# A change to a kernel

A Trainium2 kernel in raw Bass. Each change is traced through the code before it is run; then its result is given, and at the end why.

## The inputs

The reference program's inputs, by name, type and shape:

~~~text
x: float32 [32, 128, 128]
ctx_1024: float32 [32, 120, 128]
fside_BxSxS2_0: float32 [32, 128, 120]
mask_BxSxS2_ik1: int32 [32, 128, 120]
mask_1x1xSxS2_bk1: bool [1, 1, 128, 120]
g_xattn: float32 [2]
g_ffn: float32 [2]
L0_xattn_wq_k: float32 [128, 128]
L0_xattn_wq_b: float32 [128]
L0_xattn_wk_k: float32 [128, 128]
L0_xattn_wk_b: float32 [128]
L0_xattn_wv_k: float32 [128, 128]
L0_xattn_wv_b: float32 [128]
L0_xattn_wo_k: float32 [128, 128]
L0_xattn_wo_b: float32 [128]
L0_ffn_Wg: float32 [128, 8]
L0_ffn_W1: float32 [8, 128, 512]
L0_ffn_b1: float32 [8, 512]
L0_ffn_W2: float32 [8, 512, 128]
L0_ffn_b2: float32 [8, 128]
L1_xattn_w_q: float32 [128, 128]
L1_xattn_b_q: float32 [128]
L1_xattn_w_k: float32 [128, 128]
L1_xattn_b_k: float32 [128]
L1_xattn_w_v: float32 [128, 128]
L1_xattn_b_v: float32 [128]
L1_xattn_w_o: float32 [128, 128]
L1_xattn_b_o: float32 [128]
L1_ffn_Wg: float32 [8, 128]
L1_ffn_W1: float32 [8, 512, 128]
L1_ffn_b1: float32 [8, 512]
L1_ffn_Wo: float32 [128, 256]
L1_ffn_bo: float32 [128]
~~~

## The kernel

This version passes the check below. Parts that the changes do not touch are left out, as marked.

~~~python
from contextlib import ExitStack
import concourse.bass as bass
from concourse import mybir
B, S, S2, D = 32, 128, 120, 128
H = 16
DH = D // H
E = 8
HID0 = 512
HID1 = 256
TOPK = 2
TOKENS = B * S
CAP = -(-TOKENS * TOPK * 105 // (E * 100))
SLOTS = E * CAP
CB = 4
NCH = B // CB
CT = CB * S
CK = CB * S2
RING = 3
RING_Y = 8
PAIRS = H // 2
HALF = 64
SLOT_ROWS = 6 * DH
SHIFT_ROW = SLOT_ROWS
# ... lines 24 to 26 left out
SCALE = 1.0 / float(DH) ** 0.5
# ... lines 28 to 41 left out
RING_O = 8
# ... lines 43 to 50 left out
PAIRS_E = E // 2
R_UP, R_SG, R_GA, R_ACC = 3, 3, 4, 3
UNITS = B * PAIRS_E
class Waits:
    def __init__(self, eng):
        self.eng, self.stood = eng, {}
    def wait_ge(self, sem, value):
        if value > self.stood.get(sem.name, 0):
            self.stood[sem.name] = value
# ... lines 60 to 78 stand in the diff
SLOTS_ALL = after_slot(NCH - 1) + 29
def step_count(n, k):
    return n * ROUTE_STEPS + k if n < NCH else NCH * ROUTE_STEPS + (n - NCH) * WEIGH_STEPS + k
def flamingo(nc, t, out, scratch):
    top = ExitStack()
    def sem(name):
        return top.enter_context(nc.semaphore(name))
    def sems(name, n):
        return [sem(f"{name}{k}_") for k in range(n)]
# ... lines 88 to 124 left out
    vx = sb(top, "v_spread", [S2, 2, 4 * 128])
# ... lines 126 to 198 left out
    atts = (att0, att1)
    q_dram, k_dram, s_dram, den_dram, inv_dram = (scratch[n] for n in ("q", "k", "shift", "den", "inv"))
# ... lines 201 to 204 left out
    ld_first, ld_w, ld_rows = sem("ld_first"), sem("ld_w"), sems("ld_rows", 2)
    const, kop_zero, spread0, spread1 = sem("const"), sem("kop_zero"), sem("spread0"), sem("spread1")
    spare_in, ones_in = sem("spare_rows"), sems("ones_row", RING)
    cols_done, tanh_done, bo_done, run0 = sem("cols"), sem("tanh"), sem("bo"), sem("r_run0")
    ln_stats, ln_aggr, ln_pow, ln_rstd = sems("ln_stats", 2), sems("ln_aggr", 2), sems("ln_pow", 2), sems("ln_rstd", 2)
    ln_norm, ln_T, ln_Tout = sems("ln_norm", 2), sems("ln_T", 2), sems("ln_Tout", 2)
    mm_q, q_proj, q_part, q_left, q_out, q_in = sem("mm_q"), sem("q_proj"), sem("q_part"), sem("q_left"), sem("q_out"), sems("q_in", RING)
    mm_k, k_proj, k_part, k_left, k_out, k_in = sem("mm_k"), sem("k_proj"), sem("k_part"), sem("k_left"), sem("k_out"), sems("k_in", RING)
    x_bias, mm_v, v_done = sem("x_bias"), sem("mm_v"), sem("v_rows")
    mask_in, neg_done, group_in = sem("mask"), sem("neg"), sems("group", 2)
    score, row_max, shift_0, shift_part = sem("score"), sem("row_max"), sem("shift_0"), sem("shift_part")
# ... lines 216 to 222 stand in the diff
    gather, combine, ld_bo1, vbo_done = sems("gather", RING_Y), sem("combine"), sem("ld_bo1"), sem("f_bo")
    c_exp, f_xT, xT_out, xT_in, ld_last, f_less, ld_b1 = sem("c_exp"), sem("f_xT"), sem("xT_out"), sems("xT_in", 2), sems("ld_last", 2), sem("f_less"), sem("ld_b1")
    ld_f1, not_last_done, f_wh, f_wl, f_xh, f_xl = sem("ld_f1"), sem("not_last"), sem("f_wh"), sem("f_wl"), sem("f_xh"), sem("f_xl")
    f_up, f_sig, f_gated, f_sum, f_total = sem("f_up"), sem("f_sig"), sem("f_gated"), sem("f_sum"), sem("f_total")
    f_turn, f_gT, f_out, f_x, out_sem = sem("f_turn"), sem("f_gT"), sem("f_out"), sem("f_x"), sem("out")
# ... lines 228 to 244 left out
    def order_by_half(a):
        return a.rearrange("p (t i) -> p i t", i=2)
    def shift_parts_of(l, U, j):
        by_part = atts[l].sparts[:, U % 2].rearrange("p s h -> p (s h)").rearrange("p (i s t) -> p i s t", i=2, s=3)
        return by_part[:, :, j, :]
# ... lines 250 to 261 left out
    def tensor_program(pe):
        on = Waits(pe)
# ... lines 264 to 314 left out
        def turn_shift(l, i):
            U = l * B + i
            bank = misc(("s", U), shift_To, U + 1)[0:3 * H, 0:S // 2].bitcast(BF16)
            on.wait_ge(shift_part, 2 * U + 2)
            pe.transpose(bank, atts[l].sparts[:, U % 2].rearrange("p s h -> p (s h)"), ident_b).then_inc(shift_T, 1)
# ... lines 320 to 332 left out
        def weighted_sums(l, i):
# ... lines 334 to 336 left out
            on.wait_ge(v_spread, (l + 1) * U - l * B + 1 + l)
            on.wait_ge(spread1, 4)
            on.wait_ge(o_raw, U)
            if l == 0:
                on.wait_ge(gate_v, 2 * U + 2)
                on.wait_ge(gate_p, 2 * U + 2)
                for g in range(4):
                    for j in range(4):
                        h, rows = 4 * j + g, slice(32 * j, 32 * j + 32)
                        pe.matmul(sums[rows], vx[:, k2, h * 32:(h + 1) * 32], atts[0].expG[:, k2, h, :], start=(g == 0), stop=(g == 3), skip_group_check=True)
                for g in range(4):
                    for j in range(4):
                        h, rows = 4 * j + g, slice(32 * j, 32 * j + 32)
                        ins = pe.matmul(others[rows], onesx[:, g, :], expT[:, k2, h, :], start=False, stop=(g == 3), skip_group_check=True)
# ... lines 351 to 360 stand in the diff
            C = l * NCH + c
            bank = misc(("o", C), x_new, C + 1)
            on.wait_ge(o_T, C + 1)
            for b in range(CB):
                for k in range(l + 1):
                    ins = pe.matmul(bank[:, b * D:(b + 1) * D], atts[l].oT[:, k, (CB * c + b) % RING_O, :], wo[:, l + k, :], start=(k == 0), stop=(k == l))
            ins.then_inc(mm_o, 1)
        def gate_logits(n):
            bank = misc(("gate", n), rt, step_count(n, 1))
# ... lines 370 to 373 left out
        def ranks(n):
# ... lines 375 to 382 left out
        def behind(l, s):
            for P in range(1, NCH + 2):
                o, at = s - start_slot(P), prep_at(P)
# ... lines 386 to 464 left out
        def ups1(w):
            i, c, b, p = of_unit(w)
            rows = slice(b * S, (b + 1) * S)
# ... lines 468 to 494 left out
        def expert1(w):
            i_turn, i_down = row_behind(w, 1, 3), row_behind(w, 2, 1)
            if i_turn is not None:
                turn1(i_turn)
            if i_down is not None:
                down1(i_down)
            if w < UNITS:
                ups1(w)
# ... lines 503 to 512 left out
    def scalar_program(act):
        on = Waits(act)
        def normalise_rows(who, n, c):
# ... lines 516 to 524 left out
            for b in range(CB):
                act.activation(xn[:, slot, b, :], x[:, c * CB + b, :], ACT.Identity, bias=r_s[:, 3, b:b + 1], scale=r_s[:, 2, b:b + 1]).then_inc(ln_norm[who], 1)
        def take_turned(who, n):
            on.wait_ge(ln_T[who], n + 1)
            if who == 0:
                on.wait_ge(mm_q, n)
            else:
                on.wait_ge(mm_gate, n)
            if who and n >= NCH:
                on.wait_ge(not_last_done, 1)
                on.wait_ge(xT_out, 16 * (n - NCH))
                act.activation(xTs[:, :], ps[:, bank_of[("T", who, n)], :], ACT.Identity, bias=ident[:, D - 1:D], scale=not_last[:, 0:1]).then_inc(f_xT, 1)
            act.copy(xnT[:, who, :], ps[:, bank_of[("T", who, n)], :]).then_inc(ln_Tout[who], 1)
        def take_projected(k, C):
            l = C // NCH
            f, p, dram_out, part, left = split_of(k, C)
            on.wait_ge(mm_k if k else mm_q, C + 1)
            on.wait_ge(cols_done, 2)
            on.wait_ge(left, 2 * C)
            act.activation(f, ps[:, bank_of[("k" if k else "q", C)], 0:CK if k else CT], ACT.Identity, bias=cols[:, 2 * l + k:2 * l + k + 1],
                           scale=1.0 if k else SCALE).then_inc(k_proj if k else q_proj, 1)
        def part0(k, C):
            f, p, dram_out, part, left = split_of(k, C)
            on.wait_ge(k_proj if k else q_proj, C + 1)
            on.wait_ge(dram_out, 48 * C)
            act.copy(p[:, 0, :], f).then_inc(part, 1)
        def part1(k, C):
            f, p, dram_out, part, left = split_of(k, C)
            on.wait_ge(left, 2 * C + 1)
            act.copy(p[:, 1, :], f).then_inc(part, 1)
        def make_gates():
# ... lines 556 to 568 stand in the diff
            on.wait_ge(shift_out[U % 2], 16 * (U // 2))
            act.copy(atts[l].spT[:, U % 2, :], ps[0:3 * H, bank_of[("s", U)], 0:S // 2].bitcast(BF16)).then_inc(shift_To, 1)
            on.wait_ge(shift_To, U + 1)
            if l:
                on.wait_ge(shift_in[U % 4], 32 * (U // 4))
            act.dma_start(s_dram[i], atts[l].spT[:, U % 2, :]).then_inc(shift_out[U % 2], 16)
        def exps(l, i, r):
            U = l * B + i
# ... lines 577 to 579 left out
            act.activation(atts[l].expT[:, k2, 4 * r:4 * r + 4, :], ps[0:S2, T_BANKS[G % 3], :].rearrange("p (h q) -> p h q", h=4), ACT.Exp).then_inc(exp_done, 1)
        def spread_v(l, i):
            U, (c, b) = l * B + i, divmod(i, CB)
            dst, v = vx[:, i % 2, :], v_rows[:, c % 2, b, :]
            rows = list(dst.ap[0])
            on.wait_ge(v_done, l * NCH + c + 1)
            on.wait_ge(spread0, 2)
            on.wait_ge(av, U - 1)
            if l == 0:
# ... lines 589 to 608 stand in the diff
                        part1(1, C)
# ... lines 610 to 619 stand in the diff
                        part1(0, C)
            for j in range(NCH):
# ... lines 622 to 629 stand in the diff
                if l == 1 and o == POST["exp"]:
                    on.wait_ge(rt, step_count(n, 8))
                    act.activation(cw[:, 1], cw[:, 0], ACT.Exp).then_inc(c_exp, 1)
                    act.activation(csum[:, 1, :], csum[:, 0, :], ACT.Exp).then_inc(c_exp, 1)
        def attention(l):
            if l == 0:
                take_projected(1, 0)
# ... lines 637 to 639 left out
            take_turned(0, l * NCH)
            if l == 0:
                make_gates()
            take_projected(0, l * NCH)
            part0(0, l * NCH)
# ... lines 645 to 656 stand in the diff
                    take_sums(l, i - LAG_AV)
                behind(l, s)
        def e_high(n):
# ... lines 660 to 662 left out
            act.copy(xeh[:, n % 2, 0:w], ps[:, TURN_BANKS[n % 2], 0:w]).then_inc(e_T_high, 1)
        def e_gelus(n):
# ... lines 665 to 667 left out
            for q in range(NC0):
                on.wait_ge(e_up, NC0 * n + q + 1)
                act.activation(hT[:, n % 2, q, 0:w], ps[:, H_BANKS[q], 0:w], ACT.Gelu_apprx_tanh, bias=b1[:, e_, q:q + 1]).then_inc(e_gelu, 1)
# ... lines 671 to 676 left out
        def high_weights(e_):
# ... lines 678 to 680 left out
            act.copy(vh[:, e_, :], vw[:, e_, :]).then_inc(f_wh, 1)
        def high_rows(c):
            on.wait_ge(xT_in[c % 2], 16 * (c // 2 + 1))
            on.wait_ge(f_up, 2 * PAIRS_E * CB * (c - 1))
            act.copy(xh[:, c % 2, :], xT1[:, c % 2, :]).then_inc(f_xh, 1)
        def expert1(w):
            i, c, b, p = of_unit(w)
            if w == 0:
                high_rows(0)
                high_weights(0)
                high_weights(1)
            if w < PAIRS_E - 1:
                high_weights(2 * w + 2)
                high_weights(2 * w + 3)
            if b == 1 and p == 0 and c + 1 < NCH:
                high_rows(c + 1)
            if w < UNITS:
                on.wait_ge(f_up, 2 * w + 2)
                on.wait_ge(f_gated, 2 * (w - R_SG) + 2)
                up = ps[:, 2 * (w % R_UP):2 * (w % R_UP) + 2, HID1:2 * HID1]
                act.activation(sg[:, w % R_SG, :].rearrange("p (k n) -> p k n", k=2), up, ACT.Sigmoid).then_inc(f_sig, 1)
            i_turn = row_behind(w, 1, 3)
            if i_turn is not None:
                on.wait_ge(f_turn, i_turn + 1)
                on.wait_ge(f_out, i_turn - 1)
# ... lines 706 to 715 stand in the diff
            expert1(w)
    def vector_program(dve):
        on = Waits(dve)
        def stat_rows(who, n, l, c):
# ... lines 720 to 722 left out
            else:
                on.wait_ge(x_new, l * NCH + c + 1)
# ... lines 725 to 731 left out
        def rstd(who, n):
# ... lines 733 to 739 left out
            dve.scalar_tensor_tensor(r, t_, 1.5, y, ALU.add, ALU.mult).then_inc(ln_rstd[who], 1)
            on.wait_ge(ln_rstd[who], 4 * n + 3)
            dve.scalar_tensor_tensor(m_r, m_v[:, :, 0], -1.0, r, ALU.mult, ALU.mult).then_inc(ln_rstd[who], 1)
        def take_v(C):
            l = C // NCH
            on.wait_ge(mm_v, C + 1)
            on.wait_ge(v_spread, CB * (C - 1) if C <= NCH else B + 2 * CB * (C - 1 - NCH))
            dve.tensor_tensor(v_rows[:, C % 2], ps[0:S2, bank_of[("v", C)], :].rearrange("p (b d) -> p b d", b=CB),
                              bv[0:S2, l:l + 1, :].broadcast_to([S2, CB, D]), ALU.add).then_inc(v_done, 1)
        def maxima(l, i, r):
            U = l * B + i
            G = 4 * U + r
            on.wait_ge(score, G + 1)
            on.wait_ge(shift_part, 2 * U - 2)
            dve.tensor_reduce(atts[l].shift[:, U % 2, 4 * r:4 * r + 4], ps[:, S_BANKS[G % 2], 0:4 * S2].rearrange("p (h k) -> p h k", h=4),
                              AX_X, ALU.max, negate=True).then_inc(row_max, 1)
        def gate(l, i, p):
# ... lines 757 to 763 left out
        def invert(l, c):
            C, a = l * NCH + c, atts[l]
            on.wait_ge(den_in[C % 2], 16 * (C // 2 + 1))
            on.wait_ge(inv_out, 16 * (C - 1))
            dve.reciprocal(a.inv[:, c % 2, :], a.den[:, c % 2, :]).then_inc(inverse, 1)
        def scale(l, c):
            C, a = l * NCH + c, atts[l]
            lo = (CB * c) % RING_O
            on.wait_ge(o_raw, l * B + CB * (c + 1))
            if l == 0:
                on.wait_ge(inv_in[c % 2], 16 * (c // 2 + 1))
# ... lines 775 to 781 stand in the diff
            C = l * NCH + c
            xs = x[:, c * CB:(c + 1) * CB, :]
            on.wait_ge(mm_o, C + 1)
            on.wait_ge(x_bias, CB * (C + 1))
            dve.scalar_tensor_tensor(xs, ps[:, bank_of[("o", C)], :].rearrange("p (b d) -> p b d", b=CB), tg_x[:, l:l + 1], xs, ALU.mult, ALU.add).then_inc(x_new, 1)
        def take_logits(n):
            on.wait_ge(mm_gate, n + 1)
            on.wait_ge(rt, step_count(n, 0))
            dve.tensor_copy(lg[:], ps[:, bank_of[("gate", n)], 0:CB * E].rearrange("p (b e) -> p b e", b=CB)).then_inc(rt, 1)
# ... lines 791 to 799 left out
        def one_hot(n):
# ... lines 801 to 807 left out
        def choose_sum(n):
            dve.tensor_tensor(gate_e[:, 0, :], mx8[:, :, 1], mx8[:, :, 0], ALU.subtract).then_inc(rt, 1)
            on.wait_ge(rt, step_count(n, 6))
            dve.tensor_tensor(oh_b[:], oh[:, 0], oh[:, 1], ALU.add).then_inc(rt, 1)
        def take_ranks(n):
            on.wait_ge(mm_rank, n + 1)
            for j in range(TOPK):
                dve.tensor_tensor(prod[:, j], oh[:, j], ps[:, bank_of[("rank", n)], 0:CB * E].rearrange("p (b e) -> p b e", b=CB), ALU.mult).then_inc(rt, 1)
        def positions(n):
            on.wait_ge(rt, step_count(n, 10))
            dve.tensor_reduce(pos[:], prod[:], AX_X, ALU.add).then_inc(rt, 1)
            dve.tensor_reduce(tot_f[:], oh_b[:].rearrange("p b e -> p e b"), AX_X, ALU.add).then_inc(rt, 1)
            on.wait_ge(r_exp, n + 1)
            dve.tensor_scalar(gate_e[:, 2, :], gate_e[:, 1, :], 1.0, None, ALU.add).then_inc(rt, 1)
            on.wait_ge(rt, step_count(n, 11))
            dve.tensor_scalar(keep[:], pos[:], float(CAP), None, ALU.is_lt).then_inc(rt, 1)
            dve.scalar_tensor_tensor(dest[:], ixf[:], float(CAP), pos[:], ALU.mult, ALU.add).then_inc(rt, 1)
            on.wait_ge(rt, step_count(n, 12))
            dve.tensor_tensor(run_f[:], run_f[:], tot_f[:], ALU.add).then_inc(rt, 1)
            on.wait_ge(rt, step_count(n, 13))
            dve.reciprocal(gate_e[:, 0, :], gate_e[:, 2, :]).then_inc(rt, 1)
        def slots(n):
# ... lines 830 to 832 left out
            dve.tensor_scalar(tmp[:], keep[:], -SKIP, SKIP, ALU.mult, ALU.add).then_inc(rt, 1)
# ... lines 834 to 838 left out
            dve.tensor_tensor(slot_put[:, :, sl], dest[:], tmp[:], ALU.add).then_inc(rt, 1)
# ... lines 840 to 849 left out
        def combination(c):
# ... lines 851 to 854 left out
            dve.tensor_reduce(csum[:, 2, :], cw[:, 1], AX_X, ALU.add).then_inc(rt, 1)
            on.wait_ge(rt, step_count(n, 9))
            dve.scalar_tensor_tensor(csum[:, 2, :], csum[:, 2, :], EPS_GATE, csum[:, 1, :], ALU.mult, ALU.add).then_inc(rt, 1)
            on.wait_ge(rt, step_count(n, 10))
            dve.tensor_scalar(csum[:, 2, :], csum[:, 2, :], 1.0, None, ALU.add).then_inc(rt, 1)
# ... lines 860 to 863 left out
            dve.tensor_tensor(cw[:, 3], cw[:, 2], oh[:, 0], ALU.add).then_inc(rt, 1)
            on.wait_ge(rt, step_count(n, 14))
            dve.tensor_tensor(comb[:, c], cw[:, 3], inverse, ALU.mult).then_inc(rt, 1)
        def add_bo(c):
            n = NCH + c
            on.wait_ge(rt, step_count(n, 15))
            dve.tensor_reduce(csum[:, 0, :], comb[:, c], AX_X, ALU.add).then_inc(rt, 1)
# ... lines 871 to 873 left out
            for b in range(CB):
                ins = dve.scalar_tensor_tensor(x[:, c * CB + b, :], vbo[:], csum[:, 0, b:b + 1], x[:, c * CB + b, :], ALU.mult, ALU.add)
            ins.then_inc(rt, 1)
        def add_y(i):
            on.wait_ge(gather[i % RING_Y], 32 * (i // RING_Y + 1))
            dve.scalar_tensor_tensor(x[:, i, :], got[:, i % RING_Y, 0, :], slot_w[:, 0, i:i + 1], x[:, i, :], ALU.mult, ALU.add).then_inc(combine, 1)
            on.wait_ge(combine, 2 * i + 1)
            dve.scalar_tensor_tensor(x[:, i, :], got[:, i % RING_Y, 1, :], slot_w[:, 1, i:i + 1], x[:, i, :], ALU.mult, ALU.add).then_inc(combine, 1)
        def early(l, s):
# ... lines 883 to 888 stand in the diff
                    invert(l, c)
                if s - out_slot(c) == OUT["scale"]:
                    scale(l, c)
            for P in range(1, NCH):
                o, C, at = s - start_slot(P), l * NCH + P, prep_at(P)
                if l == 1 and P == 2 and -5 <= o < -1:
                    add_y(CB * P + o + 5)
                if l == 1 and P > 2 and o in (-8, -6, -4, -2):
                    add_y(CB * P + (o + 8) // 2)
                if o == at["stat"]:
                    stat_rows(0, C, l, P)
                if o == at["rstd"]:
                    rstd(0, C)
            for j in range(NCH):
                o, n = s - after_slot(j), l * NCH + j
                if o == POST["stat"]:
# ... lines 905 to 912 stand in the diff
                    one_hot(n)
                    if l == 0:
                        choose_sum(n)
# ... lines 916 to 923 stand in the diff
                        slots(n)
                else:
                    if o == POST["weigh"]:
                        combination(j)
                    if o == POST["add_bo"]:
                        add_bo(j)
        def attention(l):
            for s in range(SLOTS_MAIN):
                i, r = divmod(s, 4)
                early(l, s)
                if i < B:
                    maxima(l, i, r)
                if l == 0 and r == 2 and 0 <= i - LAG_T < B:
# ... lines 937 to 944 stand in the diff
            on.wait_ge(e_up, NC0 * NG * (e_ - 1))
            dve.tensor_copy(w1h[:, e_ % 2], w1[:, e_]).then_inc(e_w, 1)
# ... lines 947 to 952 left out
        def e_take(n):
# ... lines 954 to 958 left out
            ins = dve.tensor_tensor(yb[:, n % 3, 0:full_, :], y3[:, 0:full_, :], b2[:, e_:e_ + 1, :].broadcast_to([128, full_, D]), ALU.add)
# ... lines 960 to 980 left out
        def take_out(i):
            on.wait_ge(f_out, i + 1)
            on.wait_ge(rt, step_count(NCH + i // CB, WEIGH_STEPS))
            dve.scalar_tensor_tensor(x[:, i, :], ps[:, bank_of[("down", i)], 0:D], tg_f[:, 1:2], x[:, i, :], ALU.mult, ALU.add).then_inc(f_x, 1)
        def expert1(w):
            i, c, b, p = of_unit(w)
            if w == 0:
                low_rows(0)
                low_weights(0)
                low_weights(1)
            if w < PAIRS_E - 1:
                low_weights(2 * w + 2)
                low_weights(2 * w + 3)
            if b == 1 and p == 0 and c + 1 < NCH:
                low_rows(c + 1)
            if w < UNITS:
                on.wait_ge(f_sig, w + 1)
                on.wait_ge(rt, step_count(NCH + c, 15))
                if p == 0:
                    dst = acc[:, i % R_ACC, :]
                    on.wait_ge(f_total, i - R_ACC + 1)
                else:
                    m = (PAIRS_E - 1) * i + p - 1
                    dst = ga[:, m % R_GA, :]
                    on.wait_ge(f_sum, m - R_GA + 1)
                for k in range(2):
                    half = slice(k * HID1, (k + 1) * HID1)
                    dve.scalar_tensor_tensor(dst[:, half], ps[:, 2 * (w % R_UP) + k, 0:HID1], comb[:, c, b, 2 * p + k:2 * p + k + 1],
                                             sg[:, w % R_SG, half], ALU.mult, ALU.mult).then_inc(f_gated, 1)
            i_down = row_behind(w, 2, 1)
            if i_down is not None:
                take_out(i_down)
# ... lines 1013 to 1045 left out
    def gpsimd_program(pool):
        on = Waits(pool)
# ... lines 1048 to 1057 left out
        def left0(k, C):
            f, p, dram_out, part, left = split_of(k, C)
            on.wait_ge(part, 2 * C + 1)
            pool.tensor_tensor(f, f, p[:, 0, :], ALU.subtract).then_inc(left, 1)
        def left1(k, C):
            f, p, dram_out, part, left = split_of(k, C)
# ... lines 1064 to 1081 left out
        def rest_of_shift(l, i):
            U, a = l * B + i, atts[l]
            on.wait_ge(shift_0, 2 * U + 1)
            pool.tensor_tensor(order_by_half(a.rest[:, U % 2]), order_by_half(a.shift[:, U % 2]), shift_parts_of(l, U, 0), ALU.subtract).then_inc(shift_part, 1)
            on.wait_ge(shift_0, 2 * U + 2)
            pool.tensor_tensor(shift_parts_of(l, U, 2), order_by_half(a.rest[:, U % 2]), shift_parts_of(l, U, 1), ALU.subtract).then_inc(shift_part, 1)
        def gate(l, i, p):
# ... lines 1089 to 1095 left out
        def send(c, m):
# ... lines 1097 to 1107 left out
        def behind(l, s):
            for P in range(1, NCH + 2):
                o, C, at = s - start_slot(P), l * NCH + P, prep_at(P)
# ... lines 1111 to 1117 left out
                if P < NCH:
# ... lines 1119 to 1124 left out
                    if o == at["bias"]:
# ... lines 1126 to 1132 left out
            for j in range(NCH):
                o = s - after_slot(j)
                if o == POST["power"]:
                    powers(1, l * NCH + j)
                if l == 0 and 0 <= o - POST["send"] < CB * TOPK:
                    send(j, o - POST["send"])
# ... lines 1139 to 1146 stand in the diff
                    gate(l, i - LAG_T, 1)
                behind(l, s)
        def less_last(e_):
# ... lines 1150 to 1152 left out
        def expert1(w):
            i, c, b, p = of_unit(w)
            if w >= UNITS:
                return
            if p > 0:
                m = (PAIRS_E - 1) * i + p - 1
                on.wait_ge(f_gated, 2 * w + 2)
                on.wait_ge(f_sum, m)
                pool.tensor_tensor(acc[:, i % R_ACC, :], acc[:, i % R_ACC, :], ga[:, m % R_GA, :], ALU.add).then_inc(f_sum, 1)
            if p == PAIRS_E - 1:
                on.wait_ge(f_sum, (PAIRS_E - 1) * (i + 1))
                on.wait_ge(f_turn, i - 1)
                pool.tensor_tensor(total[:, i % 2, :], acc[:, i % R_ACC, 0:HID1], acc[:, i % R_ACC, HID1:2 * HID1], ALU.add).then_inc(f_total, 1)
# ... lines 1166 to 1178 stand in the diff
        pool.memset(vx[:], 0.0).then_inc(spread0, 1)
        pool.memset(onesx[:], 0.0).then_inc(spread0, 1)
        on.wait_ge(spread0, 2)
# ... lines 1182 to 1191 left out
        for s in range(SLOTS_MAIN, SLOTS_ALL):
# ... lines 1193 to 1214 left out
    def sync_program(sp):
        on = Waits(sp)
# ... lines 1217 to 1227 left out
        def part_out(k, C, slot, part, count, same):
# ... lines 1229 to 1231 left out
            src = p[:, part:part + 1, :].broadcast_to([D, count, width]) if same else p[:, part:part + count, :]
            if C >= NCH:
                on.wait_ge((k_in if k else q_in)[(C - NCH) % RING], (32 if k else 64) * ((C - NCH) // RING + 1))
            sp.dma_start((k_dram if k else q_dram)[c][:, slot:slot + count, :], src).then_inc(dram_out, 16)
        def parts_out(k, C, p):
# ... lines 1237 to 1241 left out
            slot, part, count, same = (((0, 0, 3, True), (3, 1, 2, True), (5, 2, 1, True)) if k else
# ... lines 1243 to 1246 left out
        def fetch_q(C):
# ... lines 1248 to 1250 left out
            for i in range(2):
                rows = slice(HALF * i + SHIFT_ROW, HALF * i + SHIFT_ROW + 3)
                sp.dma_start(qop[rows, r, :, :], t["zeros"][0:3]).then_inc(q_in[r], 16)
            on.wait_ge(q_out, 48 * (C + 1))
            for i in range(2):
                sp.dma_start(qop[HALF * i:HALF * i + SLOT_ROWS, r, :, :],
                             q_dram[c].rearrange("(t i d) s n -> i (d s) t n", i=2, d=DH)[i]).then_inc(q_in[r], 16)
        def fetch_k(C):
            r, c = C % RING, C % NCH
            ring_free(C)
            on.wait_ge(k_out, 48 * (C + 1))
            on.wait_ge(ones_in[r], 32)
            for i in range(2):
                sp.dma_start(kop[HALF * i:HALF * i + SLOT_ROWS, r, :, i, :],
                             k_dram[c].rearrange("(t i d) s n -> i (d s) t n", i=2, d=DH)[i]).then_inc(k_in[r], 16)
# ... lines 1266 to 1274 left out
        def put_shift(l, i):
# ... lines 1276 to 1278 left out
            for par in range(2):
                src = s_dram[i][par * 3 * PAIRS:(par + 1) * 3 * PAIRS, :].rearrange("(s t) q -> s t q", s=3)
                sp.dma_start(qop[HALF * par + SHIFT_ROW:HALF * par + SHIFT_ROW + 3, (l * NCH + c) % RING, :, b * S:(b + 1) * S], src).then_inc(shift_in[U % 4], 16)
        def zero_slots(k):
            flat = scratch["xe"].rearrange("n d -> (n d)")
            at = k * 128 * 1024
            w = min(1024, (SLOTS * D - at) // 128)
            sp.dma_start(flat[at:at + w * 128].rearrange("(p n) -> p n", p=128), t["zero_rows"][:, 0:w]).then_inc(zeroed, 16)
# ... lines 1287 to 1292 left out
        def send_den(l, c):
            C, o, lo = l * NCH + c, atts[l].oT, (CB * c) % RING_O
            on.wait_ge(o_raw, l * B + CB * (c + 1))
            for j in range(4):
# ... lines 1297 to 1305 stand in the diff
            on.wait_ge(inverse, C - 1)
            sp.dma_start(atts[l].den[:, c % 2, :], den_dram[c].rearrange("h b q -> (h b q)").rearrange("(p n) -> p n", p=128)).then_inc(den_in[C % 2], 16)
        def send_inverse(l, c):
            C = l * NCH + c
            on.wait_ge(inverse, C + 1)
            sp.dma_start(inv_dram[c].rearrange("h b q -> (h b q)").rearrange("(p n) -> p n", p=128), atts[l].inv[:, c % 2, :]).then_inc(inv_out, 16)
        def fetch_inverse(l, c):
            C, src, rden = l * NCH + c, inv_dram[c], atts[l].rden
            on.wait_ge(inv_out, 16 * (C + 1))
            on.wait_ge(o_T, C - 1 - l)
            if l == 0:
# ... lines 1317 to 1326 stand in the diff
        def fetch_xT(c):
            on.wait_ge(xT_out, 16 * (c + 1))
            on.wait_ge(f_xh, c - 1)
            on.wait_ge(f_xl, c - 1)
            sp.dma_start(xT1[:, c % 2, :], scratch["xT"][c]).then_inc(xT_in[c % 2], 16)
        def behind(l, s):
            for c in range(NCH):
                o = s - out_slot(c)
                if o == OUT["den_out"]:
                    send_den(l, c)
                if o == OUT["den_in"]:
                    fetch_den(l, c)
                if o == OUT["rden_out"]:
# ... lines 1340 to 1351 left out
            for P in range(1, NCH + 2):
                o, C, at = s - start_slot(P), l * NCH + P, prep_at(P)
                with_k, with_q = l == 0 or 1 < P < NCH, P < NCH
                if with_k and o in at["k_out"]:
                    parts_out(1, C, at["k_out"].index(o))
                if with_q and o in at["q_out"]:
                    parts_out(0, C, at["q_out"].index(o))
                if with_q and o == at["q_fetch"]:
                    fetch_q(C)
                if with_k and o == at["k_fetch"]:
# ... lines 1362 to 1366 left out
                    load_group(s // 16 + 1)
            if l == 1 and s % 8 == 0 and 0 < s // 8 <= E:
                bias_row(s // 8 - 1)
                if s // 8 + 1 < E:
                    last_row(s // 8 + 1)
# ... lines 1372 to 1378 stand in the diff
            e_, a, w = JOBS[n]
            full_, part_ = group_rows(n)
# ... lines 1381 to 1395 left out
        def experts0():
            on.wait_ge(x_new, NCH)
            sp.dma_start(b1[:], t["b1"]).then_inc(ld_w2, 16)
            sp.dma_start(b2[:], t["b2"].partition_broadcast(128)).then_inc(ld_w2, 16)
            for k, (lo, hi) in enumerate(((0, 1), (1, E))):
                sp.dma_start(w1[:, lo:hi], t["w1"][:, lo:hi]).then_inc(ld_e[k], 16)
                sp.dma_start(w2[:, lo:hi], t["w2"][:, lo:hi]).then_inc(ld_e[k], 16)
            e_fetch(0)
            e_fetch(1)
            for n in range(NJ):
                if n + 2 < NJ:
                    e_fetch(n + 2)
                if n >= 1:
                    e_store(n - 1)
            e_store(NJ - 1)
        def store(i, n):
            on.wait_ge(f_x, i + n)
            sp.dma_start(out[:, i:i + n, :], x[:, i:i + n, :]).then_inc(out_sem, 16)
        for dst, src in ((x[:, 0:CB, :], t["x"][:, 0:CB, :]), (ctxT[:, 0:CK], t["ctxT"][:, 0:CK]), (wk[:], t["wk"]),
                         (cols[:], t["cols"]), (ident[:], t["ident"]), (wq[:], t["wq"])):
            sp.dma_start(dst, src).then_inc(ld_first, 16)
        for dst, src in ((g_in, t["g"].partition_broadcast(S)), (bo, t["bo"].partition_broadcast(S)), (wv, t["wv"]),
                         (bv, t["bv"].partition_broadcast(S)), (cbf, t["cbf"]), (wo, t["wo"]), (iota8, t["iota8"]), (wg, t["wg"])):
            sp.dma_start(dst[:], src).then_inc(ld_w, 16)
# ... lines 1420 to 1437 left out
        for dst, src in ((vw, "f1_w1"), (vo, "f1_wo")):
            sp.dma_start(dst[:], t[src]).then_inc(ld_f1, 16)
# ... lines 1440 to 1445 left out
            parts_out(0, NCH, p)
        fetch_q(NCH)
        attention(1)
        for s in range(SLOTS_MAIN, SLOTS_ALL):
            behind(1, s)
        for c in range(NCH - 1):
            if c + 2 < NCH:
                fetch_xT(c + 2)
            store(c * CB, CB)
        for i in range(B - CB, B):
            store(i, 1)
        on.wait_ge(out_sem, 16 * (NCH - 1 + CB))
    with nc.Block() as block:
        block.tensor(tensor_program)
# ... lines 1460 to 1465 left out
def kernel(**inputs):
# ... lines 1467 to 1472 left out
    import ml_dtypes
    bf = ml_dtypes.bfloat16
# ... lines 1475 to 1482 stand in the diff
        "ctxT": c(a["ctx_1024"].reshape(B * S2, D).T),
        "groupT": c(a["fside_BxSxS2_0"].transpose(2, 0, 1)),
# ... lines 1485 to 1487 left out
        "mask1T": c(a["mask_1x1xSxS2_bk1"][0, 0].T),
        "wq": c(np.stack([a["L0_xattn_wq_k"], a["L1_xattn_w_q"].T], 1)),
        "wk": c(np.stack([a["L0_xattn_wk_k"], a["L1_xattn_w_k"].T], 1)),
        "wv": c(np.stack([a["L0_xattn_wv_k"], a["L1_xattn_w_v"].T], 1)),
        "wo": c(np.stack([a["L0_xattn_wo_k"], wo1[0], wo1[1]], 1)),
# ... lines 1493 to 1515 left out
    scratch = {
        "q": nc.dram_tensor("scratch_q", (NCH, D, 6, CT), BF16, kind="Internal").ap(),
        "k": nc.dram_tensor("scratch_k", (NCH, D, 6, CK), BF16, kind="Internal").ap(),
        "shift": nc.dram_tensor("scratch_shift", (B, 3 * H, S), BF16, kind="Internal").ap(),
        "xe": nc.dram_tensor("scratch_xe", (SLOTS, D), F32, kind="Internal").ap(),
        "den": nc.dram_tensor("scratch_den", (NCH, H, CB, S), F32, kind="Internal").ap(),
        "inv": nc.dram_tensor("scratch_inv", (NCH, H, CB, S), F32, kind="Internal").ap(),
# ... lines 1523 to 1528 left out
~~~

## The check

Each version is built for the chip and then run in the instruction-level simulator with its race detector on. The run must end, and the outputs must be finite and agree with the reference within bounds. A version can fail by a data race, a semaphore race, a deadlock, NaN or inf, wrong values, a read of memory that it has not written, or a refusal by the build. The simulator fills memory that was never written with NaN and refuses most reads of bytes that still belong to an earlier tile.

## Change 1, to the kernel above

~~~diff
--- before.py
+++ after.py
@@ -60,19 +60,19 @@
             self.eng.wait_ge(sem, value)
 def start_slot(P):
     return {1: 0, 2: 5}.get(P, 16 * (P - 2))
-NEAR = dict(k_project=0, k_take=0, k_part0=1, k_left0=1, k_part1=2, k_left1=2, k_out=(1, 2, 3), k_fetch=12,
-            stat=0, power=1, rstd=2, norm=3, turn=4, turned=4, bias=8,
-            q_project=5, q_take=5, q_part0=6, q_left0=6, q_part1=7, q_left1=7, q_out=(6, 7, 8), q_fetch=12)
-FAR = dict(k_project=0, k_take=0, k_part0=2, k_left0=3, k_part1=5, k_left1=6, k_out=(4, 7, 9), k_fetch=14,
-           stat=0, power=2, rstd=4, norm=6, turn=9, turned=9, bias=10,
-           q_project=11, q_take=11, q_part0=13, q_left0=14, q_part1=16, q_left1=17, q_out=(15, 18, 20), q_fetch=22)
+NEAR = dict(k_project=0, k_take=1, k_part0=1, k_left0=1, k_part1=2, k_left1=2, k_out=(1, 2, 3), k_fetch=12,
+            stat=0, power=1, rstd=2, norm=3, turn=4, turned=5, bias=8,
+            q_project=5, q_take=6, q_part0=6, q_left0=6, q_part1=7, q_left1=7, q_out=(6, 7, 8), q_fetch=12)
+FAR = dict(k_project=0, k_take=1, k_part0=2, k_left0=3, k_part1=5, k_left1=6, k_out=(4, 7, 9), k_fetch=14,
+           stat=0, power=2, rstd=4, norm=6, turn=9, turned=10, bias=10,
+           q_project=11, q_take=12, q_part0=13, q_left0=14, q_part1=16, q_left1=17, q_out=(15, 18, 20), q_fetch=22)
 def prep_at(P):
     return NEAR if P == 1 else FAR
-POST = dict(stat=0, power=2, rstd=4, norm=6, turn=9, turned=9, gate=11, logits=11, top=13, one_hot=14, exp=15,
-            ranks=15, take_ranks=15, positions=18, slots=19, send=20, weigh=17, add_bo=18)
+POST = dict(stat=0, power=2, rstd=4, norm=6, turn=9, turned=10, gate=11, logits=12, top=13, one_hot=14, exp=15,
+            ranks=15, take_ranks=16, positions=18, slots=19, send=20, weigh=17, add_bo=18)
 def out_slot(c):
     return 4 * (CB * c + CB - 1 + LAG_AV) + 3
-OUT = dict(den_out=1, den_in=2, invert=4, rden_out=5, rden_in=6, scale=9, project=10, add=11)
+OUT = dict(den_out=1, den_in=4, invert=7, rden_out=8, rden_in=11, scale=15, project=16, add=17)
 def after_slot(j):
     return out_slot(j) + OUT["add"] + 1
 SLOTS_MAIN = 4 * STEPS
@@ -216,7 +216,7 @@
     shift_T, shift_To, shift_out, shift_in = sem("shift_T"), sem("shift_To"), sems("shift_out", 2), sems("shift_in", 4)
     logit_T, exp_done, gate_v, gate_p, v_spread, av = sem("logit_T"), sem("exp"), sem("gate_v"), sem("gate_p"), sem("spread_v"), sem("av")
     o_raw, den_out, den_in, inverse, inv_out, inv_in = sem("o_raw"), sem("den_out"), sems("den_in", 2), sem("inverse"), sem("inv_out"), sems("inv_in", 2)
-    o_T, mm_o, x_new, spread2, inv_zero = sem("o_T"), sem("out_project"), sem("x_new"), sem("spread2"), sem("inv_zero")
+    o_T, mm_o, x_new, spread2 = sem("o_T"), sem("out_project"), sem("x_new"), sem("spread2")
     mm_gate, mm_rank, rt, r_exp, zeroed, scatter = sem("gate_mm"), sem("rank_mm"), sem("r_step"), sem("r_exp"), sem("zero_slots"), sems("scatter", 2)
     ld_w2, ld_e, e_in, e_T, e_T_high, e_T_low = sem("ld_w2"), sems("ld_e", 2), sems("xe_in", 3), sem("e_T"), sem("e_T_high"), sem("e_T_low")
     e_w, e_up, e_gelu, e_down, e_y, y_out = sem("e_w"), sem("e_up"), sem("e_gelu"), sem("e_down"), sem("e_y"), sems("y_out", 3)
@@ -351,10 +351,10 @@
             else:
                 for g in range(3):
                     for j in range(4):
-                        h, rows = 3 * j + g, slice(32 * j, 32 * j + 32)
+                        h, rows = 4 * j + g, slice(32 * j, 32 * j + 32)
                         pe.matmul(sums[rows], vx[:, k2, h * 32:(h + 1) * 32], expT[:, k2, h, :], start=(g == 0), stop=(g == 2), skip_group_check=True)
                 for j in range(4):
-                    h, rows = 12 + j, slice(32 * j, 32 * j + 32)
+                    h, rows = 4 * j + 3, slice(32 * j, 32 * j + 32)
                     ins = pe.matmul(others[rows], vx[:, k2, h * 32:(h + 1) * 32], expT[:, k2, h, :], start=False, stop=True, skip_group_check=True)
             ins.then_inc(av, 1)
         def out_project(l, c):
@@ -556,13 +556,15 @@
             on.wait_ge(ld_w, 128)
             act.activation(tg_x[:, :], g_in[:, 0:2], ACT.Tanh).then_inc(tanh_done, 1)
             act.activation(tg_f[:, :], g_in[:, 2:4], ACT.Tanh).then_inc(tanh_done, 1)
-        def split_shift(l, i):
+        def split_shift(l, i, part):
             U = l * B + i
+            if part == 1:
+                on.wait_ge(shift_part, 2 * U + 1)
+                act.copy(shift_parts_of(l, U, 1), order_by_half(atts[l].rest[:, U % 2])).then_inc(shift_0, 1)
+                return
             on.wait_ge(row_max, 4 * U + 4)
             on.wait_ge(shift_T, U - 1)
             act.copy(shift_parts_of(l, U, 0), order_by_half(atts[l].shift[:, U % 2])).then_inc(shift_0, 1)
-            on.wait_ge(shift_part, 2 * U + 1)
-            act.copy(shift_parts_of(l, U, 1), order_by_half(atts[l].rest[:, U % 2])).then_inc(shift_0, 1)
         def take_shift(l, i):
             U = l * B + i
             on.wait_ge(shift_T, U + 1)
@@ -589,20 +591,31 @@
                 act.copy(bass.AP(dst.tensor, dst.offset, [rows, [128, 4], [40, 4], [1, DH]]), v.rearrange("p (j g d) -> p j g d", j=4, g=4)).then_inc(v_spread, 1)
             else:
                 on.wait_ge(spread2, 4)
-                act.copy(bass.AP(dst.tensor, dst.offset, [rows, [96, 4], [40, 3], [1, DH]]), v[:, 0:96].rearrange("p (j g d) -> p j g d", j=4, g=3)).then_inc(v_spread, 1)
-                act.copy(bass.AP(dst.tensor, dst.offset + 12 * 32, [rows, [32, 4], [1, DH]]), v[:, 96:128].rearrange("p (j d) -> p j d", j=4)).then_inc(v_spread, 1)
+                v = v.rearrange("p (j g d) -> p j g d", j=4, g=4)
+                act.copy(bass.AP(dst.tensor, dst.offset, [rows, [128, 4], [40, 3], [1, DH]]), v[:, :, 0:3, :]).then_inc(v_spread, 1)
+                act.copy(bass.AP(dst.tensor, dst.offset + 96, [rows, [128, 4], [1, DH]]), v[:, :, 3, :]).then_inc(v_spread, 1)
         def take_sums(l, i):
             U = l * B + i
             on.wait_ge(av, U + 1)
             on.wait_ge(mm_o, l * NCH + i // CB - 1)
             on.wait_ge(den_out, 64 * (l * NCH + i // CB - 1))
             act.copy(atts[l].oT[:, :, i % RING_O, :], ps[:, BANK_AV, 0:2 * S].rearrange("p (k q) -> p k q", k=2)).then_inc(o_raw, 1)
+        def early(l, s):
+            for P in range(1, NCH + 2):
+                o, C, at = s - start_slot(P), l * NCH + P, prep_at(P)
+                if (l == 0 or 1 < P < NCH) and o == at["k_take"]:
+                    take_projected(1, C)
+                if P < NCH and o == at["turned"]:
+                    take_turned(0, C)
+                if P < NCH and o == at["q_take"]:
+                    take_projected(0, C)
+            for j in range(NCH):
+                if s - after_slot(j) == POST["turned"]:
+                    take_turned(1, l * NCH + j)
         def behind(l, s):
             for P in range(1, NCH + 2):
                 o, C, at = s - start_slot(P), l * NCH + P, prep_at(P)
                 if l == 0 or 1 < P < NCH:
-                    if o == at["k_take"]:
-                        take_projected(1, C)
                     if o == at["k_part0"]:
                         part0(1, C)
                     if o == at["k_part1"]:
@@ -610,10 +623,6 @@
                 if P < NCH:
                     if o == at["norm"]:
                         normalise_rows(0, C, P)
-                    if o == at["turned"]:
-                        take_turned(0, C)
-                    if o == at["q_take"]:
-                        take_projected(0, C)
                     if o == at["q_part0"]:
                         part0(0, C)
                     if o == at["q_part1"]:
@@ -622,8 +631,6 @@
                 o, n = s - after_slot(j), l * NCH + j
                 if o == POST["norm"]:
                     normalise_rows(1, n, j)
-                if o == POST["turned"]:
-                    take_turned(1, n)
                 if l == 0 and o == POST["exp"]:
                     on.wait_ge(rt, step_count(n, 7))
                     act.activation(gate_e[:, 1, :], gate_e[:, 0, :], ACT.Exp).then_inc(r_exp, 1)
@@ -645,12 +652,15 @@
             part1(0, l * NCH)
             for s in range(SLOTS_MAIN):
                 i, r = divmod(s, 4)
+                early(l, s)
+                if r == 2 and 0 <= i - 1 < B:
+                    take_shift(l, i - 1)
+                if r == 0 and 0 <= i - 1 < B:
+                    split_shift(l, i - 1, 0)
                 if 0 <= i - LAG_T < B:
                     exps(l, i - LAG_T, r)
-                if i < B and r == 3:
-                    split_shift(l, i)
-                if r == 1 and 0 <= i - 1 < B:
-                    take_shift(l, i - 1)
+                if r == 0 and 0 <= i - 1 < B:
+                    split_shift(l, i - 1, 1)
                 if r == 2 and 0 <= i - LAG_T < B:
                     spread_v(l, i - LAG_T)
                 if r == 3 and 0 <= i - LAG_AV < B:
@@ -706,10 +716,12 @@
                 act.copy(gT[:, i_turn % 2, :], ps[:, bank_of[("turn", i_turn)], 0:2 * S]).then_inc(f_gT, 1)
         attention(0)
         for s in range(SLOTS_MAIN, SLOTS_ALL):
+            early(0, s)
             behind(0, s)
         experts0()
         attention(1)
         for s in range(SLOTS_MAIN, SLOTS_ALL):
+            early(1, s)
             behind(1, s)
             expert1(s - SLOTS_MAIN)
         for w in range(SLOTS_ALL - SLOTS_MAIN, UNITS + 2 * PAIRS_E):
@@ -775,7 +787,7 @@
                 o = a.oT[:, 0, lo:lo + CB, :]
                 dve.tensor_tensor(o, o, a.rden[:, c % 2, :].rearrange("p (b q) -> p b q", b=CB), ALU.mult).then_inc(o_T, 1)
             else:
-                on.wait_ge(inv_in[0], 16 * NCH // 2 + 128 * (c + 1))
+                on.wait_ge(inv_in[0], 16 * NCH // 2 + 32 * (c + 1))
                 o = a.oT[:, :, lo:lo + CB, :]
                 dve.tensor_tensor(o, o, a.rden[:].rearrange("p k (b q) -> p k b q", b=CB), ALU.mult).then_inc(o_T, 1)
         def add_out(l, c):
@@ -883,6 +895,12 @@
             for c in range(NCH):
                 if s - out_slot(c) == OUT["add"]:
                     add_out(l, c)
+                if s - after_slot(c) == POST["logits"]:
+                    take_logits(l * NCH + c)
+                if l == 0 and s - after_slot(c) == POST["take_ranks"]:
+                    take_ranks(c)
+            if 0 < s < 16 * NCH and s % 16 == 13 and s // 16 + 1 < NCH:
+                take_v(l * NCH + s // 16 + 1)
         def behind(l, s):
             for c in range(NCH):
                 if s - out_slot(c) == OUT["invert"]:
@@ -905,8 +923,6 @@
                     stat_rows(1, n, l, j)
                 if o == POST["rstd"]:
                     rstd(1, n)
-                if o == POST["logits"]:
-                    take_logits(n)
                 if o == POST["top"]:
                     top_two(n)
                 if o == POST["one_hot"]:
@@ -916,8 +932,6 @@
                     else:
                         top_exponents(j)
                 if l == 0:
-                    if o == POST["take_ranks"]:
-                        take_ranks(n)
                     if o == POST["positions"]:
                         positions(n)
                     if o == POST["slots"]:
@@ -937,8 +951,6 @@
                     gate(l, i - LAG_T, 0)
                 if l == 0 and r == 3 and 0 <= i - LAG_T < B:
                     gate(l, i - LAG_T, 1)
-                if s % 16 == 12 and s // 16 + 1 < NCH:
-                    take_v(l * NCH + s // 16 + 1)
                 behind(l, s)
         def split_low0(e_):
             on.wait_ge(ld_e[min(e_, 1)], 32)
@@ -1139,8 +1151,8 @@
         def attention(l):
             for s in range(SLOTS_MAIN):
                 i, r = divmod(s, 4)
-                if i < B and r == 3:
-                    rest_of_shift(l, i)
+                if r == 0 and 0 <= i - 1 < B:
+                    rest_of_shift(l, i - 1)
                 if l == 0 and r == 2 and 0 <= i - LAG_T < B:
                     gate(l, i - LAG_T, 0)
                 if l == 0 and r == 3 and 0 <= i - LAG_T < B:
@@ -1166,13 +1178,12 @@
         def spread_again():
             on.wait_ge(av, B)
             pool.memset(vx[:], 0.0).then_inc(spread2, 1)
-            pool.memset(atts[1].rden[:], 0.0).then_inc(inv_zero, 1)
             on.wait_ge(spread2, 1)
             v = vx[:, 0, :]
             rows = list(v.ap[0])
-            pool.memset(bass.AP(v.tensor, v.offset + 24, [rows, [96, 4], [33, 3]]), 1.0).then_inc(spread2, 1)
-            pool.memset(bass.AP(v.tensor, v.offset + 512 + 24, [rows, [96, 4], [33, 3]]), 1.0).then_inc(spread2, 1)
-            pool.memset(bass.AP(v.tensor, v.offset + 12 * 32 + 24, [rows, [512, 2], [32, 4]]), 1.0).then_inc(spread2, 1)
+            pool.memset(bass.AP(v.tensor, v.offset + 24, [rows, [128, 4], [33, 3]]), 1.0).then_inc(spread2, 1)
+            pool.memset(bass.AP(v.tensor, v.offset + 512 + 24, [rows, [128, 4], [33, 3]]), 1.0).then_inc(spread2, 1)
+            pool.memset(bass.AP(v.tensor, v.offset + 96 + 24, [rows, [512, 2], [128, 4]]), 1.0).then_inc(spread2, 1)
         pool.memset(half_c[:], -0.5).then_inc(const, 1)
         clear_ring(0)
         clear_ring(1)
@@ -1297,9 +1308,9 @@
                 if l == 0:
                     sp.dma_start(den_dram[c][4 * j:4 * j + 4], o[32 * j:32 * j + 4, 1, lo:lo + CB, :]).then_inc(den_out, 16)
                 elif j < 3:
-                    sp.dma_start(den_dram[c][j:12:3], o[24 + j:128:32, 0, lo:lo + CB, :]).then_inc(den_out, 16)
+                    sp.dma_start(den_dram[c][j:H:4], o[24 + j:128:32, 0, lo:lo + CB, :]).then_inc(den_out, 16)
                 else:
-                    sp.dma_start(den_dram[c][12:16], o[24:128:32, 1, lo:lo + CB, :]).then_inc(den_out, 16)
+                    sp.dma_start(den_dram[c][3:H:4], o[24:128:32, 1, lo:lo + CB, :]).then_inc(den_out, 16)
         def fetch_den(l, c):
             C = l * NCH + c
             on.wait_ge(den_out, 64 * (C + 1))
@@ -1317,10 +1328,8 @@
                 sp.dma_start(rden[:, c % 2, :], bass.AP(src.tensor, src.offset, [[CT, H], [0, DH], [1, CT]])).then_inc(inv_in[c % 2], 16)
             else:
                 on.wait_ge(o_T, C)
-                on.wait_ge(inv_zero, 1)
-                for j in range(4):
-                    sp.dma_start(rden[32 * j:32 * j + 24, 0, :], bass.AP(src.tensor, src.offset + 3 * j * CT, [[CT, 3], [0, DH], [1, CT]])).then_inc(inv_in[0], 16)
-                    sp.dma_start(rden[32 * j:32 * j + 8, 1, :], bass.AP(src.tensor, src.offset + (12 + j) * CT, [[0, DH], [1, CT]])).then_inc(inv_in[0], 16)
+                sp.dma_start(rden[:, 0, :], bass.AP(src.tensor, src.offset, [[CT, H], [0, DH], [1, CT]])).then_inc(inv_in[0], 16)
+                sp.dma_start(rden[:, 1, :], bass.AP(src.tensor, src.offset + 3 * CT, [[4 * CT, 4], [0, 32], [1, CT]])).then_inc(inv_in[0], 16)
         def send_xT(c):
             on.wait_ge(f_xT, c + 1)
             sp.dma_start(scratch["xT"][c], xTs[:, :]).then_inc(xT_out, 16)
@@ -1372,7 +1381,7 @@
         def attention(l):
             for s in range(SLOTS_MAIN):
                 i, r = divmod(s, 4)
-                if r == 1 and 0 <= i - 1 < B:
+                if r == 3 and 0 <= i - 1 < B:
                     put_shift(l, i - 1)
                 behind(l, s)
         def e_fetch(n):
@@ -1475,8 +1484,8 @@
     f = np.float32
     eye = np.eye(128)
     wo1 = np.zeros((2, 4, 32, D), f)
-    wo1[0, :, 0:24] = a["L1_xattn_w_o"].T[0:96].reshape(4, 24, D)
-    wo1[1, :, 0:8] = a["L1_xattn_w_o"].T[96:128].reshape(4, 8, D)
+    wo1[0, :, 0:24] = a["L1_xattn_w_o"].T.reshape(4, 32, D)[:, 0:24]
+    wo1[1, :, 0:8] = a["L1_xattn_w_o"].T.reshape(4, 32, D)[:, 24:32]
     wo1 = wo1.reshape(2, 128, D)
     arrays = {
         "x": c(a["x"].transpose(1, 0, 2)),
~~~

### Trace

1. Hunks, in order.
 - Slot tables: `k_take`, `turned`, `q_take`, `logits` and `take_ranks` move one slot later; `OUT` stretches to add=17.
 - Semaphore `inv_zero` is dropped.
 - PE, layer 1: `sums` takes heads 4j+0..2 and `others` takes 4j+3.
 - ACT: `split_shift` is halved and moved to r==0 of the next step. `take_shift` moves from r==1 to r==2. A new `early` runs the takes at the head of a slot. `spread_v` gets the new head map.
 - DVE: the scale wait becomes 32 per chunk; `take_logits`, `take_ranks` and `take_v` move into `early`.
 - Pool: `rest_of_shift` moves to r==0; the `rden` memset goes; the ones sit at new offsets.
 - SP: den strides change, `rden` is fetched in two DMAs, `put_shift` moves to r==3.
 - Host: `wo1` is repacked.

2. Does the layer 1 head map agree everywhere? `spread_v` steps are [128,4],[40,3], so head 4j+g lands at 128j+32g+8g: block 4j+g, columns 8g..8g+7. The ones at 24+33g give column 24+g of that block. Thus `sums` row 32j+24+g is the denominator of head 4j+g. `den_dram[c][j:H:4]` from rows `24 + j:128:32` receives heads j, j+4, j+8, j+12. For head 4j+3, the data is at offset 96 and the one at 120, so `others` row 32j+24 goes to `[3:H:4]`. `wo1` takes 0:24 and 24:32 of each 32 rows. The maps agree.

3. Are all `rden` bytes written now that the memset is gone? Slot 0: 16 heads times 8 repeats is 128 partitions, with partition 32j+8g+d holding head 4j+g. Slot 1: 4 times 32 is 128, heads 3, 7, 11, 15, ending inside the 16 heads. Surplus rows multiply finite values by finite inverses, and `wo1` is zero there. Fully covered.

4. Semaphore count: layer 0 gives `inv_in[0]` four increments of 16, which is 64 = 16*8//2. Layer 1 then adds 32 per chunk, so c=0 waits 96, c=3 waits 192 and c=7 waits 320. Could chunk c+1's DMAs fill chunk c's count? `on.wait_ge(o_T, C)` precedes them, and `o_T` follows the scale that waited. That pairing is safe. `spread2` still reaches 1+3=4.

5. Stretched `OUT` against the 8-row `oT` ring. `take_sums` for the first row of chunk c sits at out_slot(c)-12, which is out_slot(c-2)+20. Its wait is on `mm_o` for chunk c-2, projected at +16. Four slots are left over.

6. Shift split at r==0: part 0 waits `row_max` 4U+4 (DVE, preceding slot). Pool then writes rest, and part 1 waits `shift_part` 2U+1. Pool waits for `shift_0` 2U+2 next, which ACT gives after `exps` r=0. For step 1 no `exps` run if LAG_T exceeds 1. `turn_shift(0,0)` then has its `shift_part` 2 at slot 4.

7. How many PSUM banks does `misc` rotate over? There are 8 banks. `S_BANKS[G % 2]` uses two, `T_BANKS[G % 3]` three and `BANK_AV` one. The layer 1 expert units use banks 0 to 5 (`2 * (w % R_UP)`) while turn and down use `misc`. At most two banks remain for `misc`. Its body is left out; its arguments (`shift_To, U + 1`) name the release that the bank's next user must await.

8. Question: does ACT now release these banks in an order that PE can follow? Take layer 0, slots 4 to 6. `start_slot(1)`=0 and `start_slot(2)`=5. PE slot 4 turns P=1 (NEAR turn=4). PE slot 5 projects q for P=1 (5-0=5) and k for P=2 (5-5=0). `for P in range(1, NCH + 2)` puts q before k. All of these use `misc` banks, as `bank_of[("T", ...)]`, `bank_of[("q"/"k", C)]` and `bank_of[("s", U)]` show.

9. ACT before the change, slot 5 (i=1, r=1): `take_shift(0,0)`, then in `behind` the q take and then the k take. After the change: slot 5 has only the turned take. Slot 6 runs `early(l, s)` first, with P=1 o=6 = NEAR q_take and P=2 o=1 = FAR k_take. Only then comes `if r == 2 and 0 <= i - 1 < B: take_shift(l, i - 1)`, i.e. `take_shift(0, 0)`.

10. The PE slot of `turn_shift(0,0)` is left out, but no hunk alters PE's schedule, so its place must have worked before. If PE issued s (the shift turn) after q and k, then s would reuse q's bank and wait for `q_proj`. The old ACT stood in `take_shift` before its q take, so the old version would have stopped. Hence s precedes k. With s, q, k in slot 5, k reuses s's bank and needs `shift_To` 1. With s, T, q, k (s in slot 4 or earlier), q needs `shift_To` 1. With T, s, q, k, k needs it.

11. Follow the new ACT: at slot 6 it reaches `take_projected`, whose line `on.wait_ge(mm_k if k else mm_q, C + 1)` waits for a projection PE has not issued. PE waits for `shift_To` 1. `shift_To` is incremented only by `take_shift`, later in the same ACT queue. The two queues wait on each other. Only the order q, s, k would escape, and q and k come from one P loop.

12. Does another slot with r==1 show the same pattern? FAR turn=9 for P≥3 meets s alone, so two banks suffice. Slot 5 is the tight one, and layer 1 repeats it.

13. Remaining DVE moves: `take_logits` at 12 still precedes `top` at 13. `take_ranks` at 16 lies between `one_hot` 14 and `positions` 18, so the order of `rt` increments is unchanged. `take_v` at s%16==13 follows the s%16==12 position. DVE's `early` already carried `add_out` and now runs these takes too.

14. Forecast: the head map, the `rden` fetch and the counts close. The reordering of ACT's releases around slot 6 does not. With two rotating banks, PE would wait for `take_shift` while ACT waits for PE's projection. The hidden body of `misc` and the hidden call of `turn_shift` are what could still save it. A hang is the likeliest first failure.

Verdict before the run: it deadlocks (chance of passing: 35 in 100).

### Result

The version deadlocked.

~~~text
DeadlockException: Deadlock detected!
simulate(): machine quiescent with 9 timeline(s) still parked — deadlock:
  Core 0: PE waits for ACT, ACT waits for PE.
  Core 0: PE is stuck at I-108 (EventSemaphore, just before kernel.py:290): shift_To (Sem158) is 0 and must be >= 1. ACT I-7332 (TensorCopy, kernel.py:572) would add 1, but comes 2 instructions after I-7329, where ACT is stuck; 63 more instructions would add to it.
  Core 0: ACT is stuck at I-7329 (EventSemaphore, just before kernel.py:544): mm_k (Sem138) is 2 and must be >= 3. PE I-109 (Matmult, kernel.py:290) would add 1, but comes 1 instruction after I-108, where PE is stuck; 13 more instructions would add to it.
  Core 0: DVE is stuck at I-10076 (TensorReduce, kernel.py:766): score (Sem153) is 6 and must be >= 7. PE I-113 (Matmult, kernel.py:312) would add 1, but comes 4 instructions after I-108, where PE is stuck; 249 more instructions would add to it.
  Core 0: SP is stuck at I-14876 (DMACopy, kernel.py:1246): q_part (Sem132) is 2 and must be >= 3. ACT I-7337 (TensorCopy, kernel.py:550) would add 1, but comes 5 instructions after I-7329, where ACT is stuck; 29 more instructions would add to it.
  Core 0: PL is stuck at I-13236 (TensorTensor, kernel.py:1073): q_part (Sem132) is 2 and must be >= 3. ACT I-7337 (TensorCopy, kernel.py:550) would add 1, but comes 5 instructions after I-7329, wher
~~~

## Trying a fix

Steps 9 and 11 name this cycle. The stuck `mm_k` 3 is `take_projected(1, 2)` at slot 6; PE's k matmul awaits `shift_To` 1 from `take_shift(0, 0)`. The repair puts `take_shift` ahead of `early`; it can stay at r==2, preserving the delay.

~~~diff
--- before.py
+++ after.py
@@ -653,7 +653,7 @@
             for s in range(SLOTS_MAIN):
                 i, r = divmod(s, 4)
-                early(l, s)
                 if r == 2 and 0 <= i - 1 < B:
                     take_shift(l, i - 1)
+                early(l, s)
                 if r == 0 and 0 <= i - 1 < B:
                     split_shift(l, i - 1, 0)
~~~

At slot 6 ACT now copies the shift bank and raises `shift_To` before it waits for `mm_k` 3, so PE can issue the k projection. No count or byte range changes. The order also changes where a FAR `turned` take meets r==2, such as slot 26; the turn should not block the earlier shift transpose. The remaining risk is a hidden bank order or a later race that this deadlock concealed, which seems moderate. Chance of passing: 79 in 100.

The patched version deadlocked.

~~~text
DeadlockException: Deadlock detected!
simulate(): machine quiescent with 8 timeline(s) still parked — deadlock:
  Core 0: ACT waits for SP, SP waits for ACT.
  Core 0: ACT is stuck at I-9574 (TensorCopy, kernel.py:695): xT_in0_ (Sem221) is 16 and must be >= 32. SP I-15883 (DMACopy, kernel.py:1340) would add 16, but comes 2 instructions after I-15879, where SP is stuck; 2 more instructions would add to it.
  Core 0: SP is stuck at I-15879 (DMACopy, kernel.py:1335): f_xT (Sem219) is 7 and must be >= 8. ACT I-9587 (Activation, kernel.py:536) would add 1, but comes 8 instructions after I-9574, where ACT is stuck.
  Core 0: PE is stuck at I-6333 (EventSemaphore, just before kernel.py:486): f_x (Sem241) is 3 and must be >= 4. DVE I-12655 (TensorScalarPtr, kernel.py:996) would add 1, but comes 7 instructions after I-12645, where DVE is stuck; 28 more instructions would add to it.
[cut]
~~~

### A second try, on top of the first

The first fault is gone: layer 1's experts run, and a cycle it hid shows; the message is cut. ACT's `xT_in0_` 32 is `high_rows(2)`, called by `expert1(20)` (c=1, b=1, p=0). Its source `fetch_xT(2)` stands on SP after the whole tail loop. SP is held in that loop at `f_xT` 8, the last chunk's `take_turned`, which ACT reaches after unit 20. Stretching `OUT["add"]` from 11 to 17 and `turned` from 9 to 10 moved that take 7 slots later against the units, likely past slot `SLOTS_MAIN + 20`. The fetch must precede the last send. It needs only `xT_out` 48 and chunk 0's `f_xh` and `f_xl`, so slot `SLOTS_MAIN + 8` serves and keeps the stretched table. Later fetches can stay.

~~~diff
--- before.py
+++ after.py
@@ -1458,6 +1458,8 @@
         for s in range(SLOTS_MAIN, SLOTS_ALL):
             behind(1, s)
+            if s == SLOTS_MAIN + 8:
+                fetch_xT(2)
         for c in range(NCH - 1):
-            if c + 2 < NCH:
+            if 0 < c and c + 2 < NCH:
                 fetch_xT(c + 2)
             store(c * CB, CB)
~~~

ACT and DVE finish chunk 0's splits in `expert1(0)`, eight slots before SP's new place, so `fetch_xT(2)` should not hold SP, and unit 20 finds its rows without the last send. Counts and waits are unchanged and chunk 2 is still fetched once. `fetch_xT(3)` follows the tail and is needed only at unit 36. Hidden placement of the first two fetches, a later bank cycle or a race remains the risk. Chance of passing: 77 in 100.

The patched version passed the check.

The run passed; the patched version was not run on a chip. It confirms both edits together and cures both cycles; neither count nor wait is loosened. SP may now stand at slot `SLOTS_MAIN + 8` for chunk 0's splits. "The fetch must precede the last send" holds only while `high_rows(2)` keeps its place, since a later call could serve too. `expert1(20)` rested on the left-out body of `of_unit`, and the `send_xT` call is left out as well.

## Why change 1 failed

The deciding rule comes from the code and the messages: one queue's waits are met in order, so a release may not stand behind a wait that needs it. The Trainium skill's page on PSUM calls ScalarE's queue strict FIFO, so a chip would hang too. Before the change, `take_shift` at r == 1 preceded both takes, which stood in `behind`.

The second fault breaks the same rule across ACT and SP: a fetch that a unit awaits may not stand behind a send that needs that engine's later work. Before the change, the last take came 7 slots earlier against the units, likely no later than unit 20, and that protected the late `fetch_xT(2)`.

The trace in hindsight. Steps 9 to 11 decided the first fault. One premise is false as worded: step 10 says that no hunk alters PE's schedule, but `OUT` moves `project` from 10 to 16 and `after_slot` moves with it, so PE's later work in a layer shifts. No printed hunk moves PE's work around slot 5, so the conclusion of step 10 stands.

That same shift carries the second fault, which no step looked for. Step 5 tested the stretched `OUT` against the `oT` ring alone and left out the layer 1 units, which count from `SLOTS_MAIN` and do not move with `after_slot`.

Steps 7, 8 and 10 rested on left-out lines, the body of `misc` and the call of `turn_shift`, and inferred two rotating banks and the issue order. The first message settles the doubt at slot 5: PE stopped between q and k, which fits s before q before k and rules out the escaping order. Step 12's "layer 1 repeats it" follows from the tables but was not run with the old order. The patched version keeps the head map, the `rden` fetch and the counts of steps 2 to 5, and it passed with them.

To carry over. When takes that free rotating PSUM banks are moved or delayed on one engine, list the producer's order of bank users around each slot and check that every release precedes, in the consumer's queue, any wait for a later user of that bank or for work that the producer issues after that user. When a slot table is stretched, check also the work that is counted from a fixed slot and does not move with it.
